# A change to a kernel

A Trainium2 kernel in raw Bass. Each change is traced through the code before it is run; then its result is given, and at the end why.

## The inputs

From the reference program:

~~~python
kernel_name = 'mk_xattn_ffn_d1_seqx_r2_228e2e'
~~~

The reference program's inputs, by name, type and shape:

~~~text
x: float32 [8, 1024, 1024]
ctx_2048: float32 [8, 64, 1024]
mask_BxS2_bk0: bool [8, 64]
L0_ffn_weight: float32 [1024, 1024]
L0_ffn_lora_A: float32 [8, 16, 1024]
L0_ffn_lora_B: float32 [8, 1024, 16]
L0_ffn_router_w: float32 [8, 1024]
~~~

## The kernel

This version passes the check below. Parts that the changes do not touch are left out, as marked.

~~~python
import concourse.bass as bass
from concourse import mybir
from contextlib import ExitStack
def xattn_lora_moe_kernel(
    nc: bass.Bass,
    x_in: bass.AP,
    xT_in: bass.AP,
    ctx_in: bass.AP,
    ctxT_in: bass.AP,
    mask_in: bass.AP,
    wT_in: bass.AP,
    bT_in: bass.AP,
    xn_dram: bass.AP,
    out: bass.AP,
):
    f32 = mybir.dt.float32
    f32r = mybir.dt.float32r
    u8 = mybir.dt.uint8
    u32 = mybir.dt.uint32
    ALU = mybir.AluOpType
    ACT = mybir.ActivationFunctionType
    AX = mybir.AxisListType
    P = 128
    NT, _, D = x_in.shape
    NB, M, _ = ctx_in.shape
    ER, O = bT_in.shape
    WC = wT_in.shape[2]
    LR = WC - O
    E = LR - ER
    R = ER // E
    C = D // P
    HC = C // 2
    H = 512
    TPB = NT // NB
    T2 = 2 * P
    XS = 4
    Q = 4
    QP = P // Q
    DQ = D // Q
    TS = 2
    QS = Q // TS
    EPS = 1e-5
    SCALING = 2.0
    SCALE = float(D) ** -0.5
    MASKED = 1e30
    assert D == 2 * H and O == 2 * H and M * 2 == P and ER == P and TPB % XS == 0
    SIDE = WC // 6 * 2
    W0 = O - 2 * SIDE
    GROUPS = [(0, W0 + LR), (W0 + LR, SIDE), (W0 + LR + SIDE, SIDE)]
    OUTS = [(0, W0), (W0, SIDE), (W0 + SIDE, SIDE)]
    G = len(GROUPS)
    WPARTS = 4
    CP = C // WPARTS
    def count(tile, per, more=0):
        b, j = tile
        return b * (TPB * per) + (j * per + more)
    def after(tile, n):
        return (tile[0], tile[1] + n)
    def exists(tile):
        return not isinstance(tile[0], int) or tile[0] * TPB + tile[1] < NT
    def slot(tile):
        return tile[1] % XS
    def pairs(tile, per, more=0):
        b, j = tile
        return b * (TPB // 2 * per) + (j // 2 * per + more)
    stack = ExitStack()
    with stack:
        def sb(name, shape, dt=f32):
            return stack.enter_context(nc.sbuf_tensor(name, shape, dt))
        def ps(name, shape):
            return stack.enter_context(nc.psum_tensor(name, shape, f32))
        def sem(name):
            return stack.enter_context(nc.semaphore(name))
# ... lines 74 to 79 left out
        ctx_hi = sb("ctx_hi", [P, D], f32r)
        ctx_lo = sb("ctx_lo", [P, D], f32r)
        ctx_raw = sb("ctx_raw", [P, D])
# ... lines 83 to 93 left out
        xT_raw = sb("xT_raw", [P, 2, C, T2])
        xT_hi = sb("xT_hi", [P, C, T2], f32r)
        xT_lo = sb("xT_lo", [P, C, T2], f32r)
        sT = sb("sT", [P, T2])
        x2T = sb("x2T", [P, C, P])
# ... lines 99 to 101 left out
        one_dth = sb("one_dth", [P, P])
        iota8 = sb("iota8", [P, E])
        neg_half = sb("neg_half", [P, 1])
        stats1 = sb("stats1", [P, 12])
        mean_var1 = sb("mean_var1", [P, 2])
        var_eps1 = sb("var_eps1", [P, 1])
        rstd1 = sb("rstd1", [P, 1])
        stats2 = sb("stats2", [P, 12])
        mean_var2 = sb("mean_var2", [P, 2])
        var_eps2 = sb("var_eps2", [P, 1])
        rstd2 = sb("rstd2", [P, 1])
# ... lines 113 to 123 left out
        top8 = sb("top8", [P, 8])
        top8_at = sb("top8_at", [P, 8], u32)
        top2_at = sb("top2_at", [P, 2])
        gate_num = sb("gate_num", [P, 2])
        gate_den = sb("gate_den", [P, 1])
        gate_inv = sb("gate_inv", [P, 1])
        gate = sb("gate", [P, 2])
        gate_a = sb("gate_a", [P, E])
        gate_b = sb("gate_b", [P, E])
        w_dense = sb("w_dense", [P, E])
        h = sb("h", [P, ER])
# ... lines 135 to 142 left out
        def base_bank(tile, g):
            return base_ps[g][tile[1] % len(base_ps[g])]
        def lr_ps(tile):
            return base_bank(tile, 0)[:, W0:W0 + LR]
        def half(t, i):
            return t[:, i * H:(i + 1) * H]
        def chunks(t, i):
            return t[:, i * HC:(i + 1) * HC, :].rearrange("p c n -> p (c n)")
        def c_half(t, i):
            return t[:, i * HC:(i + 1) * HC, :]
        def w_columns(t, g):
            c0, n = GROUPS[g]
            return t[:, :, c0:c0 + n]
        def w_part(t, g, r):
            return w_columns(t, g)[:, r * CP:(r + 1) * CP, :]
        def raw_part(g, r):
            return w_raw[g % 2][:, r * CP:(r + 1) * CP, 0:GROUPS[g][1]]
        x_loaded = [sem(f"x_loaded{s}") for s in range(XS)]
# ... lines 161 to 163 left out
        ctx_loaded = [sem(f"ctx_loaded{i}") for i in range(3)]
        w_loaded = [sem(f"w_loaded{g}") for g in range(G)]
        b_loaded = sem("b_loaded")
        CONSTANTS = E + 4
        constants_ready = sem("constants_ready")
        ident_zeroed = sem("ident_zeroed")
        waits_alone = sem("waits_alone")
        w_hi_done = [sem(f"w_hi_done{g}") for g in range(G)]
        w_split = [sem(f"w_split{g}") for g in range(G)]
# ... lines 173 to 179 left out
        ctx_hi_done = sem("ctx_hi_done")
        ctx_split = sem("ctx_split")
        mask_step = sem("mask_step")
        ln1_step = sem("ln1_step")
        rstd1_done = sem("rstd1_done")
        xT_hi_done = sem("xT_hi_done")
        xT_split = sem("xT_split")
        sT_done = sem("sT_done")
# ... lines 188 to 196 left out
        ln2_step = sem("ln2_step")
        rstd2_done = sem("rstd2_done")
# ... lines 199 to 205 left out
        x2T_split = sem("x2T_split")
        lr_done = sem("lr_done")
        router_step = sem("router_step")
        gate_exp_done = sem("gate_exp_done")
        h_done = sem("h_done")
# ... lines 211 to 214 left out
        FREE = 2 * G
        out_done = sem("out_done")
        block = stack.enter_context(nc.Block())
        def w_low(engine, g, r):
            engine.wait_ge(w_hi_done[g], r + 1)
            engine.tensor_tensor(w_part(w_lo, g, r), raw_part(g, r), w_part(w_hi, g, r).bitcast(f32),
                                 ALU.subtract).then_inc(w_split[g], 1)
        @block.sync
        def _(sp):
            def load_x(tile):
                b, j = tile
                sp.dma_start(x[:, slot(tile), :], x_in[b * TPB + j]).then_inc(x_loaded[slot(tile)], 16)
            def load_xT(tile):
                b, j = tile
                k = j // 2 % 2
                for i in range(2):
                    sp.dma_start(c_half(xT_raw[:, k], i), c_half(xT_in[b * (TPB // 2) + j // 2], i))\
                      .then_inc(xT_loaded[k][i], 16)
            def load_ctx(b):
                sp.dma_start(ctx_raw[0:M, :], ctx_in[b]).then_inc(ctx_loaded[0], 16)
                sp.dma_start(ctx_raw[M:P, :], ctx_in[b]).then_inc(ctx_loaded[1], 16)
                sp.dma_start(mask_raw[:, :], mask_in[b].partition_broadcast(P)).then_inc(ctx_loaded[2], 16)
            def load_w(g):
                c0, n = GROUPS[g]
                sp.dma_start(w_raw[g % 2][:, :, 0:n], wT_in[:, :, c0:c0 + n]).then_inc(w_loaded[g], 16)
            def load_ctxT(b):
                sp.dma_start(ctxT_raw[:, :, :], ctxT_in[b]).then_inc(ctxT_loaded, 16)
            def xn_out(tile):
                sp.wait_ge(xn_done, count(tile, 1, 1))
                sp.dma_start(xn_dram, xn[:, :]).then_inc(xn_stored, 16)
            def xq_in(tile):
                sp.wait_ge(xn_stored, count(tile, 16, 16))
                for a in range(Q):
                    sp.dma_start(xq[a * QP:(a + 1) * QP, :, :],
                                 xn_dram[:, a * DQ:(a + 1) * DQ].rearrange("(g n) e -> n g e", n=QP))\
                      .then_inc(xq_loaded, 16)
# ... lines 251 to 257 left out
            load_w(1)
            sp.dma_start(b_raw, bT_in).then_inc(b_loaded, 16)
            load_x((0, 2))
            xn_out((0, 0))
            xq_in((0, 0))
            sp.wait_ge(w_split[0], WPARTS)
            load_w(2)
            sp.wait_ge(xT_split, 2)
            load_xT((0, 4))
            sp.wait_ge(b_split, 1)
            load_x((0, 3))
            xn_out((0, 1))
            xq_in((0, 1))
            def step(tile):
                b, j = tile
                if exists(after(tile, 2)):
                    xn_out(after(tile, 2))
                sp.wait_ge(out_done, count(tile, G, FREE + G))
                sp.dma_start(out[b * TPB + j], x[:, slot(tile), :]).then_inc(stored[slot(tile)], 16)
                if exists(after(tile, 2)):
                    xq_in(after(tile, 2))
                if j % 2 == 1 and exists(after(tile, 5)):
                    sp.wait_ge(xT_split, pairs(after(tile, 1), 2, 2))
                    load_xT(after(tile, 5))
                if exists(after(tile, XS)):
                    sp.wait_ge(stored[slot(tile)], b * (16 * TPB // XS) + 16 * (j // XS + 1))
                    load_x(after(tile, XS))
                if j == 0 and exists((b, TPB)):
                    sp.wait_ge(ctx_split, b + 1)
                    sp.wait_ge(mask_step, b * 3 + 3)
                    load_ctx(b + 1)
                    sp.wait_ge(ctx_centred, b + 1)
                    load_ctxT(b + 1)
            with sp.Fori(0, NB - 1) as b:
# ... lines 292 to 295 left out
            for s in range(XS):
                sp.wait_ge(stored[s], 16 * NT // XS)
        @block.gpsimd
        def _(pool):
            pool.memset(ident[:, :], 0.0).then_inc(ident_zeroed, 1)
            pool.wait_ge(ident_zeroed, 1)
            pool.affine_select(out=ident[:, :], in_=ident[:, :], compare_op=ALU.not_equal, fill=1.0,
                               base=0, pattern=[[-1, P]], channel_multiplier=1).then_inc(constants_ready, 1)
            for e in range(E):
                pool.memset(iota8[:, e:e + 1], float(e)).then_inc(constants_ready, 1)
            pool.memset(gate_num[:, 0:1], 1.0).then_inc(constants_ready, 1)
            pool.memset(neg_half[:, :], -0.5).then_inc(constants_ready, 1)
            pool.wait_ge(constants_ready, CONSTANTS - 1)
            def rstd(tile, var_eps, out_, steps, done):
                pool.wait_ge(steps, count(tile, 4, 4))
                pool.tensor_tensor(out_[:, :], var_eps[:, :], neg_half[:, :], ALU.pow).then_inc(done, 1)
            def ctx_low(b):
                pool.wait_ge(ctx_hi_done, b + 1)
                pool.tensor_tensor(ctx_lo[:, :], ctx_raw[:, :], ctx_hi[:, :].bitcast(f32),
                                   ALU.subtract).then_inc(ctx_split, 1)
            def norm1(tile):
                rstd(tile, var_eps1, rstd1, ln1_step, rstd1_done)
            def norm2(tile):
                rstd(tile, var_eps2, rstd2, ln2_step, rstd2_done)
                pool.wait_ge(neg_mean2_done, count(tile, 1, 1))
                pool.wait_ge(rstd2_done, count(tile, 1, 1))
                pool.tensor_tensor(shift2[:, :], neg_mean2[:, :], rstd2[:, :], ALU.mult).then_inc(shift2_done, 1)
            def xT_low(tile, i):
                pool.wait_ge(xT_hi_done, pairs(tile, 2, i + 1))
                pool.tensor_tensor(c_half(xT_lo, i), c_half(xT_raw[:, tile[1] // 2 % 2], i),
                                   c_half(xT_hi, i).bitcast(f32), ALU.subtract).then_inc(xT_split, 1)
            def step(tile):
                b, j = tile
                if j == TPB - 2 and exists((b, TPB)):
                    ctx_low(b + 1)
                if j % 2 == 1 and exists(after(tile, 3)):
                    xT_low(after(tile, 3), 0)
                if exists(after(tile, 2)):
                    norm1(after(tile, 2))
                if j % 2 == 1 and exists(after(tile, 3)):
                    xT_low(after(tile, 3), 1)
                if exists(after(tile, 2)):
                    norm2(after(tile, 2))
            norm1((0, 0))
            ctx_low(0)
            for r in range(2, WPARTS):
                w_low(pool, 0, r)
            norm2((0, 0))
            norm1((0, 1))
            for i in range(2):
                xT_low((0, 2), i)
            pool.wait_ge(b_loaded, 16)
            pool.tensor_copy(b_hi[:, :], b_raw).then_inc(b_hi_done, 1)
            pool.wait_ge(b_hi_done, 1)
            pool.tensor_tensor(b_lo[:, :], b_raw, b_hi[:, :].bitcast(f32), ALU.subtract).then_inc(b_split, 1)
            norm2((0, 1))
            for r in range(WPARTS):
                w_low(pool, G - 1, r)
            with pool.Fori(0, NB - 1) as b:
                for j in range(TPB):
                    step((b, j))
            for j in range(TPB):
                step((NB - 1, j))
        @block.scalar
        def _(act):
            def ctxT_high(b):
                act.wait_ge(ctx_centred, b + 1)
                act.copy(ctxT[:, :, 0:M], ctxT_centred[:, :, :]).then_inc(ctxT_hi_done, 1)
            def ctx_high(b):
                act.wait_ge(ctx_loaded[0], b * 16 + 16)
                act.wait_ge(ctx_loaded[1], b * 16 + 16)
                act.wait_ge(readout_done, count((b, 0), 2))
                act.copy(ctx_hi[:, :], ctx_raw[:, :]).then_inc(ctx_hi_done, 1)
            def xT_high(tile, i):
                b, j = tile
                k = j // 2 % 2
                act.wait_ge(xT_loaded[k][i], b * (16 * TPB // 4) + 16 * (j // 4 + 1))
                act.wait_ge(sT_done, pairs(tile, 1))
                act.copy(c_half(xT_hi, i), c_half(xT_raw[:, k], i)).then_inc(xT_hi_done, 1)
            def sT_copy(tile):
                act.wait_ge(sT_done, pairs(tile, 1, 1))
                act.wait_ge(scores_done, count(tile, 1))
                act.copy(sT[:, :], s_ps[:, 0:T2]).then_inc(sT_copied, 1)
            def softmax_exp(tile):
                act.wait_ge(softmax_step, count(tile, 5, 3))
                act.wait_ge(e_split_done, count(tile, 1))
                act.wait_ge(x1_done, count(tile, 2))
                act.wait_ge(eT_done, count(tile, 1))
                act.activation(e_all[:, :], s_all[:, :], ACT.Exp, bias=neg_max[:, :],
                               accum_out=e_sum[:, :]).then_inc(exp_done, 1)
                act.activation(e_split[:, 0:M], s_all[:, :], ACT.Exp, bias=neg_max[:, :]).then_inc(exp_done, 1)
            def eT_copy(tile):
                act.wait_ge(eT_done, count(tile, 1, 1))
                act.wait_ge(readout_done, count(tile, 2))
                act.copy(eT[:, :], et_ps).then_inc(eT_copied, 1)
            def norm2(tile):
                act.wait_ge(shift2_done, count(tile, 1, 1))
                act.wait_ge(x2T_done, count(tile, TS))
                act.activation(xn[:, :], x[:, slot(tile), :], ACT.Identity, bias=shift2[:, :],
                               scale=rstd2[:, :]).then_inc(xn_done, 1)
            def x2T_high(tile):
                act.wait_ge(x2T_done, count(tile, TS, TS))
                for i in range(2):
                    act.copy(chunks(xT2_hi[:, tile[1] % 2], i), chunks(x2T, i)).then_inc(x2T_hi_done, 1)
            def gate_exp(tile):
                act.wait_ge(router_step, count(tile, 9, 1))
                act.activation(gate_num[:, 1:2], top8[:, 0:1], ACT.Exp, bias=top8[:, 1:2],
                               scale=-1.0).then_inc(gate_exp_done, 1)
            def hT_high(tile):
                act.wait_ge(hT_done, count(tile, 1, 1))
                act.copy(hT_hi[:, :], h_ps[:, 0:P]).then_inc(hT_hi_done, 1)
            def w_high(g, r):
                act.wait_ge(w_loaded[g], 16)
                act.copy(w_part(w_hi, g, r), raw_part(g, r)).then_inc(w_hi_done[g], 1)
            def step(tile):
                b, j = tile
                nxt, nxt2 = after(tile, 1), after(tile, 2)
                if exists(nxt):
                    norm2(nxt)
                if j % 2 == 1 and exists(after(tile, 3)):
                    for i in range(2):
                        xT_high(after(tile, 3), i)
                if j == TPB - 2 and exists((b, TPB)):
                    ctx_high(b + 1)
                gate_exp(tile)
                if j % 2 == 0 and exists(nxt2):
                    sT_copy(nxt2)
                if exists(nxt2):
                    softmax_exp(nxt2)
                if j == TPB - 3 and exists((b, TPB)):
                    ctxT_high(b + 1)
                hT_high(tile)
                if exists(nxt2):
                    eT_copy(nxt2)
                if exists(nxt):
                    x2T_high(nxt)
            act.wait_ge(constants_ready, CONSTANTS - 1)
            act.activation(one_dth[:, :], ident[:, :], ACT.Copy, bias=1.0 / D, scale=0.0).then_inc(constants_ready, 1)
            act.wait_ge(constants_ready, CONSTANTS)
            ctxT_high(0)
            for i in range(2):
                xT_high((0, 0), i)
            ctx_high(0)
            sT_copy((0, 0))
            softmax_exp((0, 0))
            w_high(0, 0)
            eT_copy((0, 0))
            for r in range(1, WPARTS):
                w_high(0, r)
            for i in range(2):
                xT_high((0, 2), i)
            norm2((0, 0))
            softmax_exp((0, 1))
            eT_copy((0, 1))
            x2T_high((0, 0))
            for g in range(1, G):
                for r in range(WPARTS):
                    w_high(g, r)
# ... lines 454 to 457 left out
                step((NB - 1, j))
        @block.vector
        def _(dve):
            def mask(b):
                dve.wait_ge(ctx_loaded[2], b * 16 + 16)
                dve.tensor_copy(mask_f[:, :], mask_raw[:, :]).then_inc(mask_step, 1)
                dve.wait_ge(mask_step, b * 3 + 1)
                dve.tensor_scalar(mask_bias[:, :], mask_f[:, :], -1.0, MASKED, ALU.add, ALU.mult)\
                   .then_inc(mask_step, 1)
                dve.reduce_max(any_valid[:, :], mask_f[:, :], AX.X).then_inc(mask_step, 1)
            def ctx_sum_chunks(b):
                dve.wait_ge(ctxT_loaded, b * 16 + 16)
                dve.tensor_reduce(out=ctx_sum[:, :], in_=ctxT_raw[:, :, :].rearrange("p c m -> p m c"), axis=AX.X,
                                  op=ALU.add).then_inc(ctx_sum_done, 1)
            def ctx_centre(b):
                dve.wait_ge(ctx_mean_done, b + 1)
                dve.tensor_tensor(ctxT_centred[:, :, :], ctxT_raw[:, :, :],
                                  h_ps[:, P:P + M].unsqueeze(1).to_broadcast([P, C, M]),
                                  ALU.subtract).then_inc(ctx_centred, 1)
            def ctxT_low(b):
                dve.wait_ge(ctxT_hi_done, b + 1)
                dve.tensor_tensor(ctxT[:, :, M:2 * M], ctxT_centred[:, :, :], ctxT[:, :, 0:M].bitcast(f32),
                                  ALU.subtract).then_inc(ctxT_split, 1)
            def norm_stats(tile, stats, mean_var, var_eps, steps, times):
                for i in range(2):
                    dve.bn_stats(stats[:, 6 * i:6 * i + 6], half(x[:, slot(tile), :], i)).then_inc(steps, 1)
                dve.wait_ge(steps, count(tile, 4, 2))
                dve.sem_inc(waits_alone, 1)
                dve.bn_aggr(mean_var[:, :], stats[:, :]).then_inc(steps, 1)
                dve.wait_ge(steps, count(tile, 4, 3))
                dve.tensor_scalar(var_eps[:, :], mean_var[:, 1:2], EPS, times, ALU.add, ALU.mult).then_inc(steps, 1)
            def norm1_stats(tile):
                b, j = tile
                dve.wait_ge(x_loaded[slot(tile)], b * (16 * TPB // XS) + 16 * (j // XS + 1))
                norm_stats(tile, stats1, mean_var1, var_eps1, ln1_step, SCALE ** -2)
            def xT_low(tile, i):
                dve.wait_ge(xT_hi_done, pairs(tile, 2, i + 1))
                dve.tensor_tensor(c_half(xT_lo, i), c_half(xT_raw[:, tile[1] // 2 % 2], i),
                                  c_half(xT_hi, i).bitcast(f32), ALU.subtract).then_inc(xT_split, 1)
            def softmax_scores(tile):
                b, j = tile
                if j % TPB == 0:
                    dve.wait_ge(mask_step, b * 3 + (j // TPB * 3 + 3))
                dve.wait_ge(rstd1_done, count(tile, 1, 1))
                dve.wait_ge(scores_done, count(tile, 1, 1))
                dve.scalar_tensor_tensor(out=s_part[:, :], in0=st_ps[:, M:2 * M], scalar=rstd1[:, :],
                                         in1=mask_bias[:, :], op0=ALU.mult, op1=ALU.add).then_inc(softmax_step, 1)
                dve.wait_ge(softmax_step, count(tile, 5, 1))
                dve.scalar_tensor_tensor(out=s_all[:, :], in0=st_ps[:, 0:M], scalar=rstd1[:, :],
                                         in1=s_part[:, :], op0=ALU.mult, op1=ALU.add).then_inc(softmax_step, 1)
                dve.wait_ge(softmax_step, count(tile, 5, 2))
                dve.tensor_reduce(out=neg_max[:, :], in_=s_all[:, :], axis=AX.X, op=ALU.max,
                                  negate=True).then_inc(softmax_step, 1)
            def softmax_split(tile):
                dve.wait_ge(exp_done, count(tile, 2, 2))
                dve.tensor_tensor(e_split[:, M:2 * M], e_all[:, :], e_split[:, 0:M].bitcast(f32),
                                  ALU.subtract).then_inc(e_split_done, 1)
                dve.reciprocal(e_inv[:, :], e_sum[:, :]).then_inc(softmax_step, 1)
                dve.wait_ge(softmax_step, count(tile, 5, 4))
                dve.tensor_tensor(e_scale[:, :], e_inv[:, :], any_valid[:, :], ALU.mult).then_inc(softmax_step, 1)
            def add_readout(tile):
                dve.wait_ge(softmax_step, count(tile, 5, 5))
                for i in range(2):
                    xh = half(x[:, slot(tile), :], i)
                    dve.wait_ge(readout_done, count(tile, 2, i + 1))
                    dve.scalar_tensor_tensor(out=xh, in0=half(ro_ps, i), scalar=e_scale[:, :], in1=xh,
                                             op0=ALU.mult, op1=ALU.add).then_inc(x1_done, 1)
            def norm2_stats(tile):
                dve.wait_ge(x1_done, count(tile, 2, 2))
                norm_stats(tile, stats2, mean_var2, var_eps2, ln2_step, 1.0)
                dve.tensor_scalar(neg_mean2[:, :], mean_var2[:, 0:1], -1.0, None, ALU.mult).then_inc(neg_mean2_done, 1)
            def x2_transposes(tile, i):
                dve.wait_ge(xq_loaded, count(tile, 16 * Q, 16 * Q))
                out_ = x2T[:, :, :].rearrange("p c (g n) -> p g c n", n=QP)
                dve.transpose(out_[:, i * QS:(i + 1) * QS],
                              xq[:, i * QS:(i + 1) * QS, :].rearrange("p g (c n) -> p g c n", n=QP)).then_inc(x2T_done, 1)
            def x2T_low(tile):
                k = tile[1] % 2
                for i in range(2):
                    dve.wait_ge(x2T_hi_done, count(tile, 2, i + 1))
                    dve.tensor_tensor(chunks(xT2_lo[:, k], i), chunks(x2T, i), chunks(xT2_hi[:, k], i).bitcast(f32),
                                      ALU.subtract).then_inc(x2T_split, 1)
            def router_top(tile):
                logits = lr_ps(tile)[:, ER:LR]
                dve.wait_ge(lr_done, count(tile, 1, 1))
                dve.sem_inc(waits_alone, 1)
                dve.max(top8[:, :], logits).then_inc(router_step, 1)
                dve.wait_ge(router_step, count(tile, 9, 1))
                dve.sem_inc(waits_alone, 1)
                dve.max_index(top8_at[:, :], top8[:, :], logits).then_inc(router_step, 1)
                dve.wait_ge(router_step, count(tile, 9, 2))
                dve.tensor_copy(top2_at[:, :], top8_at[:, 0:2]).then_inc(router_step, 1)
            def router_gate(tile):
                dve.wait_ge(gate_exp_done, count(tile, 1, 1))
                dve.tensor_scalar_add(gate_den[:, :], gate_num[:, 1:2], 1.0).then_inc(router_step, 1)
                dve.wait_ge(router_step, count(tile, 9, 4))
                dve.reciprocal(gate_inv[:, :], gate_den[:, :]).then_inc(router_step, 1)
                dve.wait_ge(router_step, count(tile, 9, 5))
                dve.tensor_scalar(gate[:, :], gate_num[:, :], gate_inv[:, :], SCALING, ALU.mult, ALU.mult)\
                   .then_inc(router_step, 1)
                dve.wait_ge(router_step, count(tile, 9, 6))
                dve.tensor_scalar(gate_a[:, :], iota8[:, :], top2_at[:, 0:1], gate[:, 0:1], ALU.is_equal, ALU.mult)\
                   .then_inc(router_step, 1)
                dve.tensor_scalar(gate_b[:, :], iota8[:, :], top2_at[:, 1:2], gate[:, 1:2], ALU.is_equal, ALU.mult)\
                   .then_inc(router_step, 1)
                dve.wait_ge(router_step, count(tile, 9, 8))
                dve.tensor_tensor(w_dense[:, :], gate_a[:, :], gate_b[:, :], ALU.add).then_inc(router_step, 1)
                dve.wait_ge(router_step, count(tile, 9, 9))
                dve.tensor_tensor(h[:, :].rearrange("p (e r) -> p e r", r=R),
                                  lr_ps(tile)[:, 0:ER].rearrange("p (e r) -> p e r", r=R),
                                  w_dense[:, :].unsqueeze(2).to_broadcast([P, E, R]),
                                  ALU.mult).then_inc(h_done, 1)
            def hT_low(tile):
                dve.wait_ge(hT_hi_done, count(tile, 1, 1))
                dve.tensor_tensor(hT_lo[:, :], h_ps[:, 0:P], hT_hi[:, :].bitcast(f32),
                                  ALU.subtract).then_inc(hT_split, 1)
            def add_base(tile, g):
                o0, n = OUTS[g]
                xg = x[:, slot(tile), o0:o0 + n]
                dve.wait_ge(base_done, count(tile, G, g + 1))
                dve.tensor_tensor(xg, base_bank(tile, g)[:, 0:n], xg, ALU.add).then_inc(out_done, 1)
            def step(tile):
                b, j = tile
                nxt, nxt2 = after(tile, 1), after(tile, 2)
                if exists(nxt2):
                    norm1_stats(nxt2)
                if j == TPB - 2 and exists((b, TPB)):
                    mask(b + 1)
                router_top(tile)
                if j == TPB - 3 and exists((b, TPB)):
                    ctx_centre(b + 1)
                router_gate(tile)
                if exists(nxt2):
                    softmax_scores(nxt2)
                if exists(nxt):
                    x2_transposes(nxt, 0)
                if exists(nxt2):
                    softmax_split(nxt2)
                if exists(nxt):
                    x2_transposes(nxt, 1)
                hT_low(tile)
                if j == TPB - 4 and exists((b, TPB)):
                    ctx_sum_chunks(b + 1)
                if j == TPB - 3 and exists((b, TPB)):
                    ctxT_low(b + 1)
                if exists(nxt):
                    x2T_low(nxt)
                if exists(nxt2):
                    add_readout(nxt2)
                    norm2_stats(nxt2)
                for g in range(G):
                    add_base(tile, g)
            dve.sem_inc(out_done, FREE)
            dve.wait_ge(constants_ready, CONSTANTS)
            ctx_sum_chunks(0)
            ctx_centre(0)
            ctxT_low(0)
            for i in range(2):
                xT_low((0, 0), i)
            norm1_stats((0, 0))
            mask(0)
            softmax_scores((0, 0))
            softmax_split((0, 0))
            w_low(dve, 0, 0)
            w_low(dve, 0, 1)
            add_readout((0, 0))
            norm2_stats((0, 0))
            norm1_stats((0, 1))
            softmax_scores((0, 1))
            softmax_split((0, 1))
            for i in range(TS):
# ... lines 629 to 640 left out
        def _(pe):
            def three(out_, a_hi, a_lo, w_h, w_l, start, stop, again=False):
                pe.matmul(out_, a_hi, w_h, start=start, stop=False, skip_group_check=again)
                pe.matmul(out_, a_hi, w_l, start=False, stop=False, skip_group_check=again)
                return pe.matmul(out_, a_lo, w_h, start=False, stop=stop, skip_group_check=again)
            def ctx_mean(b):
                pe.wait_ge(ctx_sum_done, b + 1)
                pe.matmul(h_ps[:, P:P + M], one_dth[:, :], ctx_sum[:, :], start=True, stop=True).then_inc(ctx_mean_done, 1)
            def pair_scores(tile):
                b, j = tile
                if j % TPB == 0:
                    pe.wait_ge(ctxT_split, b + j // TPB + 1)
                for c in range(C):
                    if c % HC == 0:
                        pe.wait_ge(xT_split, pairs(tile, 2, c // HC + 1))
                    pe.matmul(s_ps[:, 0:T2], ctxT[:, c, :], xT_hi[:, c, :], start=(c == 0), stop=False)
                    mm = pe.matmul(s_ps[:, 0:T2], ctxT[:, c, :], xT_lo[:, c, :], start=False, stop=(c == C - 1))
                mm.then_inc(sT_done, 1)
            def scores(tile):
                k = tile[1] % 2
                pe.wait_ge(sT_copied, pairs(tile, 1, 1))
                pe.wait_ge(x1_done, count(tile, 2))
                pe.transpose(st_ps, sT[:, k * P:(k + 1) * P], ident[:, :]).then_inc(scores_done, 1)
            def e_transpose(tile):
                pe.wait_ge(e_split_done, count(tile, 1, 1))
                pe.transpose(et_ps, e_split[:, :].bitcast(f32), ident[:, :]).then_inc(eT_done, 1)
            def readout(tile):
                b, j = tile
                if j % TPB == 0:
                    pe.wait_ge(ctx_split, b + j // TPB + 1)
                pe.wait_ge(eT_copied, count(tile, 1, 1))
                for i in range(2):
                    pe.matmul(half(ro_ps, i), eT[:, :], half(ctx_hi, i), start=True, stop=False)
                    pe.matmul(half(ro_ps, i), eT[:, :], half(ctx_lo, i), start=False, stop=True)\
                      .then_inc(readout_done, 1)
            def base(tile, g, chunks_):
                k = tile[1] % 2
                ps_ = base_bank(tile, g)[:, 0:GROUPS[g][1]]
                if chunks_[0] == 0:
                    if tile[1] == 0:
                        pe.wait_ge(w_split[g], WPARTS)
                    pe.wait_ge(out_done, count(tile, G, FREE - len(base_ps[g]) * G + g + 1))
                for c in chunks_:
                    if g == 0 and c % HC == 0:
                        pe.wait_ge(x2T_split, count(tile, 2, c // HC + 1))
                    mm = three(ps_, xT2_hi[:, k, c, :], xT2_lo[:, k, c, :], w_columns(w_hi, g)[:, c, :],
                               w_columns(w_lo, g)[:, c, :], c == 0, g == 0 and c == C - 1)
                if g == 0 and c == C - 1:
                    mm.then_inc(lr_done, 1)
            def h_transpose(tile):
                pe.wait_ge(h_done, count(tile, 1, 1))
                pe.transpose(h_ps[:, 0:P], h[:, :], ident[:, :]).then_inc(hT_done, 1)
            def lora_second(tile, g):
                o0, n = OUTS[g]
                if tile[1] == 0:
                    pe.wait_ge(b_split, 1)
                pe.wait_ge(hT_split, count(tile, 1, 1))
                three(base_bank(tile, g)[:, 0:n], hT_hi[:, :], hT_lo[:, :], b_hi[:, o0:o0 + n], b_lo[:, o0:o0 + n],
                      False, True, again=(g == 0)).then_inc(base_done, 1)
            def step(tile):
                b, j = tile
                nxt, nxt2 = after(tile, 1), after(tile, 2)
                base(tile, 0, range(C))
                if j == TPB - 3 and exists((b, TPB)):
                    ctx_mean(b + 1)
                if j % 2 == 0 and exists(nxt2):
                    pair_scores(nxt2)
                base(tile, 1, range(5))
                if exists(nxt2):
                    scores(nxt2)
                base(tile, 1, range(5, C))
                if j == TPB - 3 and exists((b, TPB)):
                    pe.wait_ge(ctx_centred, b + 2)
                base(tile, 2, range(1))
                h_transpose(tile)
                base(tile, 2, range(1, 3))
                if exists(nxt2):
                    e_transpose(nxt2)
                base(tile, 2, range(3, 5))
                if exists(nxt2):
                    readout(nxt2)
                base(tile, 2, range(5, C))
                for g in range(G):
                    lora_second(tile, g)
            pe.wait_ge(constants_ready, CONSTANTS)
            ctx_mean(0)
            pair_scores((0, 0))
# ... lines 728 to 738 left out
def kernel(x, ctx_2048, mask_BxS2_bk0, L0_ffn_weight, L0_ffn_lora_A, L0_ffn_lora_B, L0_ffn_router_w):
# ... lines 740 to 743 left out
    P = 128
    def by_contraction(a):
        n, d = a.shape
        return np.ascontiguousarray(a.T.reshape(d // P, P, n).transpose(1, 0, 2))
    def by_quadrants(a):
        n, d = a.shape
        return np.ascontiguousarray(a.T.reshape(4, d // P, P // 4, n).transpose(0, 2, 1, 3).reshape(P, d // P, n))
# ... lines 751 to 753 left out
    B, S, D = x.shape
    E, R, _ = lora_a.shape
    O = weight.shape[0]
# ... lines 757 to 767 left out
    args = [nc.dram_tensor(f"in_{n}", a.shape, mb.dt.from_np(a.dtype), kind="ExternalInput").ap()
            for n, a in arrays.items()]
    out = nc.dram_tensor("out", (B * S // P, P, O), mb.dt.float32, kind="ExternalOutput").ap()
    xn_dram = nc.dram_tensor("xn_dram", (P, D), mb.dt.float32, kind="Internal").ap()
# ... lines 772 to 775 left out
~~~

## The check

Each version is built for the chip and then run in the instruction-level simulator with its race detector on. The run must end, and the outputs must be finite and agree with the reference within bounds. A version can fail by a data race, a semaphore race, a deadlock, NaN or inf, wrong values, a read of memory that it has not written, or a refusal by the build. The simulator fills memory that was never written with NaN and refuses most reads of bytes that still belong to an earlier tile.

## Change 1, to the kernel above

~~~diff
--- before.py
+++ after.py
@@ -102,8 +102,8 @@
         one_dth = sb("one_dth", [P, P])
         iota8 = sb("iota8", [P, E])
         neg_half = sb("neg_half", [P, 1])
-        stats1 = sb("stats1", [P, 12])
-        mean_var1 = sb("mean_var1", [P, 2])
+        neg_mean1 = sb("neg_mean1", [P, 1])
+        sum_sq1 = sb("sum_sq1", [P, 1])
         var_eps1 = sb("var_eps1", [P, 1])
         rstd1 = sb("rstd1", [P, 1])
         stats2 = sb("stats2", [P, 12])
@@ -124,11 +124,9 @@
         top8 = sb("top8", [P, 8])
         top8_at = sb("top8_at", [P, 8], u32)
         top2_at = sb("top2_at", [P, 2])
-        gate_num = sb("gate_num", [P, 2])
+        gate_num = sb("gate_num", [P, 1])
         gate_den = sb("gate_den", [P, 1])
         gate_inv = sb("gate_inv", [P, 1])
-        gate = sb("gate", [P, 2])
-        gate_a = sb("gate_a", [P, E])
         gate_b = sb("gate_b", [P, E])
         w_dense = sb("w_dense", [P, E])
         h = sb("h", [P, ER])
@@ -164,7 +162,7 @@
         ctx_loaded = [sem(f"ctx_loaded{i}") for i in range(3)]
         w_loaded = [sem(f"w_loaded{g}") for g in range(G)]
         b_loaded = sem("b_loaded")
-        CONSTANTS = E + 4
+        CONSTANTS = E + 3
         constants_ready = sem("constants_ready")
         ident_zeroed = sem("ident_zeroed")
         waits_alone = sem("waits_alone")
@@ -181,6 +179,7 @@
         ctx_split = sem("ctx_split")
         mask_step = sem("mask_step")
         ln1_step = sem("ln1_step")
+        var_eps1_done = sem("var_eps1_done")
         rstd1_done = sem("rstd1_done")
         xT_hi_done = sem("xT_hi_done")
         xT_split = sem("xT_split")
@@ -276,9 +275,9 @@
                 sp.dma_start(out[b * TPB + j], x[:, slot(tile), :]).then_inc(stored[slot(tile)], 16)
                 if exists(after(tile, 2)):
                     xq_in(after(tile, 2))
-                if j % 2 == 1 and exists(after(tile, 5)):
-                    sp.wait_ge(xT_split, pairs(after(tile, 1), 2, 2))
-                    load_xT(after(tile, 5))
+                if j % 2 == 0 and exists(after(tile, 6)):
+                    sp.wait_ge(xT_split, pairs(after(tile, 2), 2, 2))
+                    load_xT(after(tile, 6))
                 if exists(after(tile, XS)):
                     sp.wait_ge(stored[slot(tile)], b * (16 * TPB // XS) + 16 * (j // XS + 1))
                     load_x(after(tile, XS))
@@ -303,47 +302,28 @@
                                base=0, pattern=[[-1, P]], channel_multiplier=1).then_inc(constants_ready, 1)
             for e in range(E):
                 pool.memset(iota8[:, e:e + 1], float(e)).then_inc(constants_ready, 1)
-            pool.memset(gate_num[:, 0:1], 1.0).then_inc(constants_ready, 1)
             pool.memset(neg_half[:, :], -0.5).then_inc(constants_ready, 1)
             pool.wait_ge(constants_ready, CONSTANTS - 1)
-            def rstd(tile, var_eps, out_, steps, done):
-                pool.wait_ge(steps, count(tile, 4, 4))
-                pool.tensor_tensor(out_[:, :], var_eps[:, :], neg_half[:, :], ALU.pow).then_inc(done, 1)
-            def ctx_low(b):
-                pool.wait_ge(ctx_hi_done, b + 1)
-                pool.tensor_tensor(ctx_lo[:, :], ctx_raw[:, :], ctx_hi[:, :].bitcast(f32),
-                                   ALU.subtract).then_inc(ctx_split, 1)
             def norm1(tile):
-                rstd(tile, var_eps1, rstd1, ln1_step, rstd1_done)
+                pool.wait_ge(ln1_step, count(tile, 2, 2))
+                pool.tensor_scalar(var_eps1[:, :], sum_sq1[:, :], EPS * D, None, ALU.add).then_inc(var_eps1_done, 1)
+                pool.wait_ge(var_eps1_done, count(tile, 1, 1))
+                pool.tensor_tensor(rstd1[:, :], var_eps1[:, :], neg_half[:, :], ALU.pow).then_inc(rstd1_done, 1)
             def norm2(tile):
-                rstd(tile, var_eps2, rstd2, ln2_step, rstd2_done)
+                pool.wait_ge(ln2_step, count(tile, 4, 4))
+                pool.tensor_tensor(rstd2[:, :], var_eps2[:, :], neg_half[:, :], ALU.pow).then_inc(rstd2_done, 1)
                 pool.wait_ge(neg_mean2_done, count(tile, 1, 1))
                 pool.wait_ge(rstd2_done, count(tile, 1, 1))
                 pool.tensor_tensor(shift2[:, :], neg_mean2[:, :], rstd2[:, :], ALU.mult).then_inc(shift2_done, 1)
-            def xT_low(tile, i):
-                pool.wait_ge(xT_hi_done, pairs(tile, 2, i + 1))
-                pool.tensor_tensor(c_half(xT_lo, i), c_half(xT_raw[:, tile[1] // 2 % 2], i),
-                                   c_half(xT_hi, i).bitcast(f32), ALU.subtract).then_inc(xT_split, 1)
             def step(tile):
-                b, j = tile
-                if j == TPB - 2 and exists((b, TPB)):
-                    ctx_low(b + 1)
-                if j % 2 == 1 and exists(after(tile, 3)):
-                    xT_low(after(tile, 3), 0)
                 if exists(after(tile, 2)):
                     norm1(after(tile, 2))
-                if j % 2 == 1 and exists(after(tile, 3)):
-                    xT_low(after(tile, 3), 1)
-                if exists(after(tile, 2)):
                     norm2(after(tile, 2))
             norm1((0, 0))
-            ctx_low(0)
             for r in range(2, WPARTS):
                 w_low(pool, 0, r)
+            norm1((0, 1))
             norm2((0, 0))
-            norm1((0, 1))
-            for i in range(2):
-                xT_low((0, 2), i)
             pool.wait_ge(b_loaded, 16)
             pool.tensor_copy(b_hi[:, :], b_raw).then_inc(b_hi_done, 1)
             pool.wait_ge(b_hi_done, 1)
@@ -366,6 +346,17 @@
                 act.wait_ge(ctx_loaded[1], b * 16 + 16)
                 act.wait_ge(readout_done, count((b, 0), 2))
                 act.copy(ctx_hi[:, :], ctx_raw[:, :]).then_inc(ctx_hi_done, 1)
+            def norm1(tile):
+                b, j = tile
+                xs = x[:, slot(tile), :]
+                junk = x2T[:, :, :].rearrange("p c n -> p (c n)")
+                act.wait_ge(x_loaded[slot(tile)], b * (16 * TPB // XS) + 16 * (j // XS + 1))
+                act.wait_ge(rstd1_done, count(tile, 1))
+                if not isinstance(b, int) or b > 0 or j > 1:
+                    act.wait_ge(x2T_split, count(tile, 2, -2))
+                act.activation(junk, xs, ACT.Identity, scale=-1.0 / D, accum_out=neg_mean1[:, :]).then_inc(ln1_step, 1)
+                act.wait_ge(ln1_step, count(tile, 2, 1))
+                act.activation(junk, xs, ACT.Square, bias=neg_mean1[:, :], accum_out=sum_sq1[:, :]).then_inc(ln1_step, 1)
             def xT_high(tile, i):
                 b, j = tile
                 k = j // 2 % 2
@@ -398,8 +389,8 @@
                 for i in range(2):
                     act.copy(chunks(xT2_hi[:, tile[1] % 2], i), chunks(x2T, i)).then_inc(x2T_hi_done, 1)
             def gate_exp(tile):
-                act.wait_ge(router_step, count(tile, 9, 1))
-                act.activation(gate_num[:, 1:2], top8[:, 0:1], ACT.Exp, bias=top8[:, 1:2],
+                act.wait_ge(router_step, count(tile, 7, 1))
+                act.activation(gate_num[:, :], top8[:, 0:1], ACT.Exp, bias=top8[:, 1:2],
                                scale=-1.0).then_inc(gate_exp_done, 1)
             def hT_high(tile):
                 act.wait_ge(hT_done, count(tile, 1, 1))
@@ -412,12 +403,14 @@
                 nxt, nxt2 = after(tile, 1), after(tile, 2)
                 if exists(nxt):
                     norm2(nxt)
+                if exists(nxt2):
+                    norm1(nxt2)
+                gate_exp(tile)
+                if j == TPB - 2 and exists((b, TPB)):
+                    ctx_high(b + 1)
                 if j % 2 == 1 and exists(after(tile, 3)):
                     for i in range(2):
                         xT_high(after(tile, 3), i)
-                if j == TPB - 2 and exists((b, TPB)):
-                    ctx_high(b + 1)
-                gate_exp(tile)
                 if j % 2 == 0 and exists(nxt2):
                     sT_copy(nxt2)
                 if exists(nxt2):
@@ -435,6 +428,7 @@
             ctxT_high(0)
             for i in range(2):
                 xT_high((0, 0), i)
+            norm1((0, 0))
             ctx_high(0)
             sT_copy((0, 0))
             softmax_exp((0, 0))
@@ -442,11 +436,12 @@
             eT_copy((0, 0))
             for r in range(1, WPARTS):
                 w_high(0, r)
-            for i in range(2):
-                xT_high((0, 2), i)
+            norm1((0, 1))
             norm2((0, 0))
             softmax_exp((0, 1))
             eT_copy((0, 1))
+            for i in range(2):
+                xT_high((0, 2), i)
             x2T_high((0, 0))
             for g in range(1, G):
                 for r in range(WPARTS):
@@ -458,6 +453,10 @@
                 step((NB - 1, j))
         @block.vector
         def _(dve):
+            def ctx_low(b):
+                dve.wait_ge(ctx_hi_done, b + 1)
+                dve.tensor_tensor(ctx_lo[:, :], ctx_raw[:, :], ctx_hi[:, :].bitcast(f32),
+                                  ALU.subtract).then_inc(ctx_split, 1)
             def mask(b):
                 dve.wait_ge(ctx_loaded[2], b * 16 + 16)
                 dve.tensor_copy(mask_f[:, :], mask_raw[:, :]).then_inc(mask_step, 1)
@@ -478,18 +477,6 @@
                 dve.wait_ge(ctxT_hi_done, b + 1)
                 dve.tensor_tensor(ctxT[:, :, M:2 * M], ctxT_centred[:, :, :], ctxT[:, :, 0:M].bitcast(f32),
                                   ALU.subtract).then_inc(ctxT_split, 1)
-            def norm_stats(tile, stats, mean_var, var_eps, steps, times):
-                for i in range(2):
-                    dve.bn_stats(stats[:, 6 * i:6 * i + 6], half(x[:, slot(tile), :], i)).then_inc(steps, 1)
-                dve.wait_ge(steps, count(tile, 4, 2))
-                dve.sem_inc(waits_alone, 1)
-                dve.bn_aggr(mean_var[:, :], stats[:, :]).then_inc(steps, 1)
-                dve.wait_ge(steps, count(tile, 4, 3))
-                dve.tensor_scalar(var_eps[:, :], mean_var[:, 1:2], EPS, times, ALU.add, ALU.mult).then_inc(steps, 1)
-            def norm1_stats(tile):
-                b, j = tile
-                dve.wait_ge(x_loaded[slot(tile)], b * (16 * TPB // XS) + 16 * (j // XS + 1))
-                norm_stats(tile, stats1, mean_var1, var_eps1, ln1_step, SCALE ** -2)
             def xT_low(tile, i):
                 dve.wait_ge(xT_hi_done, pairs(tile, 2, i + 1))
                 dve.tensor_tensor(c_half(xT_lo, i), c_half(xT_raw[:, tile[1] // 2 % 2], i),
@@ -524,7 +511,13 @@
                                              op0=ALU.mult, op1=ALU.add).then_inc(x1_done, 1)
             def norm2_stats(tile):
                 dve.wait_ge(x1_done, count(tile, 2, 2))
-                norm_stats(tile, stats2, mean_var2, var_eps2, ln2_step, 1.0)
+                for i in range(2):
+                    dve.bn_stats(stats2[:, 6 * i:6 * i + 6], half(x[:, slot(tile), :], i)).then_inc(ln2_step, 1)
+                dve.wait_ge(ln2_step, count(tile, 4, 2))
+                dve.sem_inc(waits_alone, 1)
+                dve.bn_aggr(mean_var2[:, :], stats2[:, :]).then_inc(ln2_step, 1)
+                dve.wait_ge(ln2_step, count(tile, 4, 3))
+                dve.tensor_scalar(var_eps2[:, :], mean_var2[:, 1:2], EPS, None, ALU.add).then_inc(ln2_step, 1)
                 dve.tensor_scalar(neg_mean2[:, :], mean_var2[:, 0:1], -1.0, None, ALU.mult).then_inc(neg_mean2_done, 1)
             def x2_transposes(tile, i):
                 dve.wait_ge(xq_loaded, count(tile, 16 * Q, 16 * Q))
@@ -542,31 +535,28 @@
                 dve.wait_ge(lr_done, count(tile, 1, 1))
                 dve.sem_inc(waits_alone, 1)
                 dve.max(top8[:, :], logits).then_inc(router_step, 1)
-                dve.wait_ge(router_step, count(tile, 9, 1))
+                dve.wait_ge(router_step, count(tile, 7, 1))
                 dve.sem_inc(waits_alone, 1)
                 dve.max_index(top8_at[:, :], top8[:, :], logits).then_inc(router_step, 1)
-                dve.wait_ge(router_step, count(tile, 9, 2))
+                dve.wait_ge(router_step, count(tile, 7, 2))
                 dve.tensor_copy(top2_at[:, :], top8_at[:, 0:2]).then_inc(router_step, 1)
             def router_gate(tile):
                 dve.wait_ge(gate_exp_done, count(tile, 1, 1))
-                dve.tensor_scalar_add(gate_den[:, :], gate_num[:, 1:2], 1.0).then_inc(router_step, 1)
-                dve.wait_ge(router_step, count(tile, 9, 4))
+                dve.tensor_scalar(gate_den[:, :], gate_num[:, :], 1.0, 1.0 / SCALING, ALU.add, ALU.mult)\
+                   .then_inc(router_step, 1)
+                dve.tensor_scalar(gate_b[:, :], iota8[:, :], top2_at[:, 1:2], gate_num[:, :], ALU.is_equal, ALU.mult)\
+                   .then_inc(router_step, 1)
+                dve.wait_ge(router_step, count(tile, 7, 4))
                 dve.reciprocal(gate_inv[:, :], gate_den[:, :]).then_inc(router_step, 1)
-                dve.wait_ge(router_step, count(tile, 9, 5))
-                dve.tensor_scalar(gate[:, :], gate_num[:, :], gate_inv[:, :], SCALING, ALU.mult, ALU.mult)\
-                   .then_inc(router_step, 1)
-                dve.wait_ge(router_step, count(tile, 9, 6))
-                dve.tensor_scalar(gate_a[:, :], iota8[:, :], top2_at[:, 0:1], gate[:, 0:1], ALU.is_equal, ALU.mult)\
-                   .then_inc(router_step, 1)
-                dve.tensor_scalar(gate_b[:, :], iota8[:, :], top2_at[:, 1:2], gate[:, 1:2], ALU.is_equal, ALU.mult)\
-                   .then_inc(router_step, 1)
-                dve.wait_ge(router_step, count(tile, 9, 8))
-                dve.tensor_tensor(w_dense[:, :], gate_a[:, :], gate_b[:, :], ALU.add).then_inc(router_step, 1)
-                dve.wait_ge(router_step, count(tile, 9, 9))
-                dve.tensor_tensor(h[:, :].rearrange("p (e r) -> p e r", r=R),
-                                  lr_ps(tile)[:, 0:ER].rearrange("p (e r) -> p e r", r=R),
-                                  w_dense[:, :].unsqueeze(2).to_broadcast([P, E, R]),
-                                  ALU.mult).then_inc(h_done, 1)
+                dve.wait_ge(router_step, count(tile, 7, 5))
+                dve.scalar_tensor_tensor(out=w_dense[:, :], in0=iota8[:, :], scalar=top2_at[:, 0:1], in1=gate_b[:, :],
+                                         op0=ALU.is_equal, op1=ALU.add).then_inc(router_step, 1)
+                dve.wait_ge(router_step, count(tile, 7, 7))
+                dve.scalar_tensor_tensor(out=h[:, :].rearrange("p (e r) -> p e r", r=R),
+                                         in0=lr_ps(tile)[:, 0:ER].rearrange("p (e r) -> p e r", r=R),
+                                         scalar=gate_inv[:, :],
+                                         in1=w_dense[:, :].unsqueeze(2).to_broadcast([P, E, R]),
+                                         op0=ALU.mult, op1=ALU.mult).then_inc(h_done, 1)
             def hT_low(tile):
                 dve.wait_ge(hT_hi_done, count(tile, 1, 1))
                 dve.tensor_tensor(hT_lo[:, :], h_ps[:, 0:P], hT_hi[:, :].bitcast(f32),
@@ -579,8 +569,9 @@
             def step(tile):
                 b, j = tile
                 nxt, nxt2 = after(tile, 1), after(tile, 2)
-                if exists(nxt2):
-                    norm1_stats(nxt2)
+                if j % 2 == 0 and exists(nxt2):
+                    for i in range(2):
+                        xT_low(nxt2, i)
                 if j == TPB - 2 and exists((b, TPB)):
                     mask(b + 1)
                 router_top(tile)
@@ -589,12 +580,12 @@
                 router_gate(tile)
                 if exists(nxt2):
                     softmax_scores(nxt2)
+                    softmax_split(nxt2)
+                if j == TPB - 2 and exists((b, TPB)):
+                    ctx_low(b + 1)
                 if exists(nxt):
-                    x2_transposes(nxt, 0)
-                if exists(nxt2):
-                    softmax_split(nxt2)
-                if exists(nxt):
-                    x2_transposes(nxt, 1)
+                    for i in range(TS):
+                        x2_transposes(nxt, i)
                 hT_low(tile)
                 if j == TPB - 4 and exists((b, TPB)):
                     ctx_sum_chunks(b + 1)
@@ -614,15 +605,14 @@
             ctxT_low(0)
             for i in range(2):
                 xT_low((0, 0), i)
-            norm1_stats((0, 0))
             mask(0)
             softmax_scores((0, 0))
             softmax_split((0, 0))
+            ctx_low(0)
             w_low(dve, 0, 0)
             w_low(dve, 0, 1)
             add_readout((0, 0))
             norm2_stats((0, 0))
-            norm1_stats((0, 1))
             softmax_scores((0, 1))
             softmax_split((0, 1))
             for i in range(TS):
@@ -705,21 +695,21 @@
                     ctx_mean(b + 1)
                 if j % 2 == 0 and exists(nxt2):
                     pair_scores(nxt2)
-                base(tile, 1, range(5))
+                base(tile, 1, range(4))
                 if exists(nxt2):
                     scores(nxt2)
-                base(tile, 1, range(5, C))
+                base(tile, 1, range(4, C))
                 if j == TPB - 3 and exists((b, TPB)):
                     pe.wait_ge(ctx_centred, b + 2)
                 base(tile, 2, range(1))
                 h_transpose(tile)
-                base(tile, 2, range(1, 3))
+                base(tile, 2, range(1, 4))
                 if exists(nxt2):
                     e_transpose(nxt2)
-                base(tile, 2, range(3, 5))
+                base(tile, 2, range(4, 6))
                 if exists(nxt2):
                     readout(nxt2)
-                base(tile, 2, range(5, C))
+                base(tile, 2, range(6, C))
                 for g in range(G):
                     lora_second(tile, g)
             pe.wait_ge(constants_ready, CONSTANTS)
~~~

### Trace

1. Hunks in order.
 - Buffers: `stats1`, `mean_var1`, `gate`, `gate_a` go; `neg_mean1`, `sum_sq1` [P,1] come; `gate_num` shrinks to [P,1]. Space falls.
 - `CONSTANTS` becomes E+3; semaphore `var_eps1_done` is added.
 - Sync: `load_xT(after(tile, 6))` at even j instead of `after(tile, 5)` at odd j.
 - Pool: the `gate_num` memset, `ctx_low` and `xT_low` go; `norm1` gains an add; prologue reordered.
 - Scalar: new `norm1` using `x2T` as junk; `gate_exp` on the 7-count; step and prologue reordered.
 - Vector: gains `ctx_low` and all `xT_low`; loses `norm1_stats`; router goes from 9 to 7 increments; split moved before both transposes.
 - Tensor: chunk ranges of `base` recut.

2. Constants. Increments are one for `affine_select`, E for `iota8`, one for `neg_half`, one for `one_dth`: E+3. Pool and Scalar wait for E+2 first, which is exactly Pool's share. Closed.

3. xT prefetch. At tile 0 the load is for tile 6: pair 3, slot 1, last used by pair 1. The wait is `pairs((0,2),2,2)` = 4, both halves of pair 1. At tile 2, pair 4 takes slot 0 after `xT_split` reaches 6, pair 2. The set of loaded tiles equals the old one. DVE produces the split of pair 1 at the start of step 0, well before `out_done` of tile 0, so Sync cannot stall there. `xT_high` still waits for `sT_done` of the preceding pair, which protects `xT_hi` and, through `xT_hi_done`, `xT_lo`.

4. Does the junk write damage `x2T`? `norm1(T+2)` on Scalar in step T waits `x2T_split` >= 2(T+2)-2 = 2T+2, so `x2T_low` has finished for tiles 0..T, and `x2T_high` precedes it. For T=0 that is 2, met by the prologue. The next writer, `x2_transposes(T+1)`, stands after `softmax_scores(T+2)`, which waits `rstd1_done` for T+2; that follows both junk activations through `ln1_step` and Pool. Tiles 0 and 1 need no wait, since the first transposes follow `softmax_scores((0, 1))`. The last tiles have no `nxt2` and no junk. Closed by `dve.wait_ge(rstd1_done, count(tile, 1, 1))`.

5. The norm1 values. First activation: neg_mean1 = sum(-x/D). Second: sum of (x-mean)^2 = D*var, after `act.wait_ge(ln1_step, count(tile, 2, 1))`. Adding EPS*D gives D(var+eps), and power -0.5 yields the old SCALE-scaled result. `neg_mean1` and `sum_sq1` are rewritten only after `rstd1_done` covers the previous tile. `rstd1` for T+2 is written after Scalar passed `softmax_exp(T+1)`, whose wait on `softmax_step` 5(T+1)+3 covers both reads of the old `rstd1`. Closed.

6. `norm2` keeps its values: `var_eps2` drops a factor of 1.0. Pool writes `shift2(T+2)` after `ln2_step`, which follows `exp_done(T+2)`, which follows Scalar's `norm2(T+1)` in its queue; the old read is done with before.

7. Cycle check on the moved work. In the prologue Scalar runs `norm1((0, 1))` after the `w_high(0, r)` calls that Pool's `w_low` needs, and Pool runs `norm1((0, 1))` before `norm2((0, 0))`, matching Scalar's order. `ctx_low(0)` on DVE follows `softmax_split((0, 0))`; Scalar's `ctx_high(0)` is earlier, and the readout that needs `ctx_split` precedes `add_readout`. At j = TPB-2, `ctx_high` waits for readouts whose last is issued in Tensor step TPB-3. DVE's `ctx_low` comes before the `add_readout` that depends on it. No cycle appears. The lines of some prologue loads and of the Tensor prologue are left out.

8. Tensor ranges. Group 1 covers 0..3 and 4..7; group 2 covers 0, 1..3, 4..5, 6..7, with C = 8 since D = 1024. Complete.

9. Router arithmetic. gate_den = (1+e)/2, gate_inv = 2/(1+e), gate_b = (iota==second)*e, w_dense = (iota==first)+gate_b, h = lr*gate_inv*w_dense. This equals the old gates. `scalar_tensor_tensor` reads one tensor from PSUM and one from SBUF, which is legal.

10. Router waits, counted for tile T: `max` 1, `max_index` 2, `top2_at` copy 3, `gate_den` 4, `gate_b` 5, `gate_inv` 6, `w_dense` 7. Reciprocal waits for 4, w_dense for 5, h for 7; each covers what it reads. What covers `gate_b`? It reads `top2_at[:, 1:2]`, written by increment 3, and `gate_num`. The only wait ahead of it in `router_gate` is `dve.wait_ge(gate_exp_done, count(tile, 1, 1))`.

11. Could that wait imply increment 3? `gate_exp` on Scalar waits `router_step` >= 7T+1, the `max` alone. So `gate_exp_done` says nothing about the copy. DVE's own last router wait before is 7T+2, before the copy. In the old code the reader of `top2_at` stood after `dve.wait_ge(router_step, count(tile, 9, 6))`, which covered the copy; the removed chain took that wait along. The sequence is now copy, (wait on Scalar), `gate_den`, `gate_b`, with no semaphore covering the copy.

12. Is queue order enough? The Trainium skill's VectorE page says the pipeline drain does not make a same-engine read-after-write safe, that a per-partition scalar operand can be read stale, and that AWS's compiler treats such a dependency as needing a semaphore. It also measured that one intervening DVE op removes the staleness; `gate_den` is such an op, so silicon values might be right. A detector that asks for a semaphore edge finds none. The surrounding printed router and norm code waits explicitly on its own semaphores for every such read, distance-two cases included (h waits for `gate_inv` and `w_dense`).

13. Reuse: `gate_num` for T+1 is written after `router_step` 7T+8, past both reads of tile T. Closed.

14. Weighing: the junk reuse of `x2T` is ordered; space, counts and values hold. The one open place is `gate_b` reading `top2_at` after an unwaited copy on the same engine, present in every tile from the first. The forecast is a reported data race on `top2_at`; the doubt is whether the detector accepts the in-order queue with an op between.

Verdict before the run: it fails with a data race (chance of passing: 30 in 100).

### Result

The version failed with a data race.

~~~text
RaceCondition: Single-core race (core 0)
READ(top2_at) without proper synchronization with prior op WRITE(top2_at) which is DVE instruction #50, but this READ is only synchronized with DVE instructions through #49.
Prior Instruction I-1442 : DVE TensorCopy wait:S[router_step]>=R[DVE_tmp_1439] out=[dt.float32@top2_at_set:[[2, 128], [1, 2]]] in=[dt.uint32@top8_at_set:[[8, 128], [1, 2]]]  update:S[router_step]++1
Current Instruction I-1445 : DVE TensorScalarPtr out=[dt.float32@gate_b_set:[[8, 128], [1, 8]]] in=[dt.float32@iota8_set:[[8, 128], [1, 8]], dt.float32@top2_at_set+1:[[2, 128], [1, 1]], dt.float32@gate_num_set:[[1, 128], [1, 1]]] op0=AluOpType.is_equal reverse0=False op1=AluOpType.mult reverse1=False apply_transpose=False is_tensor_scalar_addr=False is_scalar_tensor_tensor=False is_tensor_tensor_scan=False negate_second_output=False  update:S[router_step]++1
~~~

## Trying a fix

Steps 10 and 11 found this. The prior instruction, DVE #50, is the `top2_at` copy, increment 3 of `router_step`; I-1445 is `gate_b`, synchronized only through #49, `max_index`. A wait for `count(tile, 7, 3)` ahead of `gate_den` supplies the missing edge.

~~~diff
--- before.py
+++ after.py
@@ -543,4 +543,5 @@
             def router_gate(tile):
                 dve.wait_ge(gate_exp_done, count(tile, 1, 1))
+                dve.wait_ge(router_step, count(tile, 7, 3))
                 dve.tensor_scalar(gate_den[:, :], gate_num[:, :], 1.0, 1.0 / SCALING, ALU.add, ALU.mult)\
                    .then_inc(router_step, 1)
~~~

Before `gate_den` the count can reach 7T+3 only through `max`, `max_index` and the copy, so the wait covers `top2_at` and cannot deadlock on a later increment. No increment is added, so all 7-counts and space stay. `w_dense` is covered by its wait for 5. The remaining risk is a second race the early stop hid, in the junk use of `x2T` or the moved `xT_low` and `ctx_low`; their orders recount cleanly. Chance of passing: 88 in 100.

The patched version passed the check.

The run confirms that the missing edge was the only fault the check reported; the patched version was not run on a chip. The added wait cures it, adds no increment and keeps the whole change. It gives up one overlap: `gate_den` also waits for the copy, which it does not read. Placing the existing wait for `count(tile, 7, 4)` ahead of `gate_b` would also cover the copy.

## Why change 1 failed

The rule is that a Vector read needs a wait or an explicit drain that covers the Vector write it depends on; queue order does not replace it. In the first kernel `count(tile, 9, 6)` stood before both readers of `top2_at`.

On a chip (not run), the Trainium skill's VectorE page says the drain does not make a same-engine read-after-write safe, yet measured that one intervening DVE op removes the staleness. `gate_den` intervenes here, so harm is unlikely, though no ordering is promised.

The trace in hindsight. The trace's forecast of a data race was right, and steps 10 and 11 decided it. Step 14 left open whether the detector accepts queue order with an op between; the result settles that it does not, since `gate_den` stood there. Steps 3, 4 and 7 rest partly on left-out prologue lines, as step 7 says for its own. The patched version's run reported no second fault.

To carry over. When an instruction is moved ahead of a wait, or a chain of waits is shortened, recount for each operand, per-partition scalars included, whether a remaining wait reaches its writer's increment; a wait on another engine covers only that engine's own work and what it had itself waited for.
